# A change to a kernel

A Trainium2 kernel in Tile for eight cores. Each change is traced through the code before it is run; then its result is given, and at the end why.

## The inputs

From the reference program:

~~~python
kernel_name = 'mk_conv_preact_d2_conv_nchw512_ab1c07'
_drawn_inputs = setup_float32
def setup_float32(seed: int = 0):
    np.random.seed(seed)
    _w = jnp.asarray
    def _rec_inputs():
        import jax
        import jax.numpy as jnp
        _gk = jax.random.key(0)
        x = -0.0002928 + 1 * jax.random.normal(jax.random.fold_in(_gk, 1), (8, 512, 32, 32), jnp.float32)
        return x
    x = _rec_inputs()
    def _L0_conv_setup():
        import jax, jax.numpy as jnp
        import numpy as np
        DIM = 512
        NUM_HEADS = 8
        KEY_DIM = 64
        VALUE_DIM = 64
        key = jax.random.key(0)
        k1, k2, k3, k4, k5 = jax.random.split(key, 5)
        s = DIM ** (-0.5)
        x = jax.random.normal(k1, (8, DIM, 32, 32), dtype=jnp.float32)
        query_proj = jax.random.normal(k2, (NUM_HEADS, KEY_DIM, DIM), dtype=jnp.float32) * s
        key_proj = jax.random.normal(k3, (DIM, KEY_DIM), dtype=jnp.float32) * s
        value_proj = jax.random.normal(k4, (DIM, VALUE_DIM), dtype=jnp.float32) * s
        out_proj = jax.random.normal(k5, (DIM, NUM_HEADS, VALUE_DIM), dtype=jnp.float32) * s
        return {'x': x, 'query_proj': query_proj, 'key_proj': key_proj, 'value_proj': value_proj, 'out_proj': out_proj}
    _L0_conv_all = _L0_conv_setup()
    _L0_conv_in = {k: v for k, v in _L0_conv_all.items() if k in ('query_proj', 'key_proj', 'value_proj', 'out_proj', )}
    del _L0_conv_all
    def _L1_conv_setup():
        import jax, jax.numpy as jnp
        import numpy as np
        key = jax.random.key(0)
        k1, k2, k3, k4, k5 = jax.random.split(key, 5)
        B, Cin, H, W = (64, 512, 28, 28)
        Cout, Rout, Rin, KH, KW = (512, 128, 128, 3, 3)
        scale = 0.05
        return {'x': jax.random.normal(k1, (B, Cin, H, W), dtype=jnp.float32), 'first_factor': jax.random.normal(k2, (Rin, Cin), dtype=jnp.float32) * scale, 'core_tensor': jax.random.normal(k3, (Rout, Rin, KH, KW), dtype=jnp.float32) * scale, 'last_factor': jax.random.normal(k4, (Cout, Rout), dtype=jnp.float32) * scale, 'bias': jax.random.normal(k5, (Cout,), dtype=jnp.float32) * scale}
    _L1_conv_all = _L1_conv_setup()
    _L1_conv_in = {k: v for k, v in _L1_conv_all.items() if k in ('first_factor', 'core_tensor', 'last_factor', 'bias', )}
    del _L1_conv_all
    return {
        "x": x,
        "L0_conv_query_proj": _L0_conv_in["query_proj"],
        "L0_conv_key_proj": _L0_conv_in["key_proj"],
        "L0_conv_value_proj": _L0_conv_in["value_proj"],
        "L0_conv_out_proj": _L0_conv_in["out_proj"],
        "L1_conv_first_factor": _L1_conv_in["first_factor"],
        "L1_conv_core_tensor": _L1_conv_in["core_tensor"],
        "L1_conv_last_factor": _L1_conv_in["last_factor"],
        "L1_conv_bias": _L1_conv_in["bias"],
    }
def setup_float32(seed=0):
    import zlib
    import numpy as np
    out = dict(_drawn_inputs(seed))
    spreads = {}
    factors = {}
    for name, (base, spread) in spreads.items():
        noise = np.random.default_rng([zlib.crc32(name.encode()), seed]).standard_normal(out[name].shape)
        drawn = base * np.exp(spread * noise) if base else spread * noise
        out[name] = jnp.asarray(drawn.astype(out[name].dtype))
    for name, factor in factors.items():
        out[name] = (out[name] * factor).astype(out[name].dtype)
    return out
def setup_inputs():
    return {k: jnp.asarray(v).astype(jnp.bfloat16) for k, v in setup_float32(0).items()}
~~~

## The kernel

This version passes the check below.

~~~python
import numpy as np
import ml_dtypes
import concourse.bass as bass
import concourse.tile as tile
from concourse import mybir
from concourse.libnrt import (
    PhysicalAddress,
    get_dma_mask_from_physical,
    logical_to_physical_core_id,
)
F32 = mybir.dt.float32
BF16 = mybir.dt.bfloat16
ACT = mybir.ActivationFunctionType
ALU = mybir.AluOpType
def input_shard_spec():
    return {"x": (("core_a", "core_b", "hbm"), None, None, None)}
def kernel(tc: tile.TileContext, ins: dict, outs: list) -> None:
    nc = tc.nc
    out = outs[0]
    x = ins["x"][0].rearrange("(t p) h w -> p t (h w)", p=128)
    wq = ins["L0_conv_query_proj"].rearrange("h k d -> (h k) d").rearrange("(c p) d -> p c d", p=128)
    wk = ins["L0_conv_key_proj"].rearrange("(t p) k -> p t k", p=128)
    wv = ins["L0_conv_value_proj"].rearrange("(t p) k -> p t k", p=128)
    wo = ins["L0_conv_out_proj"].rearrange("d h v -> d (h v)").rearrange("(t p) e -> p t e", p=128)
    ff = ins["L1_conv_first_factor"]
    core = ins["L1_conv_core_tensor"].rearrange("p q a b -> p q (a b)")
    lf = ins["L1_conv_last_factor"].rearrange("(t p) r -> p t r", p=128)
    bias = ins["L1_conv_bias"].rearrange("(t p) -> p t", p=128)
    ident_np = np.eye(128, dtype=np.float32).astype(ml_dtypes.bfloat16)
    group_np = np.kron(np.eye(8), np.full((16, 16), 1.0 / 16)).astype(np.float32)
    ident_d = nc.inline_tensor(ident_np, name="ident_c")
    group_d = nc.inline_tensor(group_np, name="group_c")
    with (
        tc.tile_pool(name="const", bufs=1) as cp,
        tc.tile_pool(name="pp", bufs=3) as pp,
        tc.tile_pool(name="small", bufs=4) as sp,
        tc.tile_pool(name="psS", bufs=2, space=bass.MemoryType.PSUM) as psS,
        tc.tile_pool(name="psO", bufs=1, space=bass.MemoryType.PSUM) as psO,
        tc.tile_pool(name="psM", bufs=2, space=bass.MemoryType.PSUM) as psM,
    ):
        fixed = tc.manual_schedule(engines={mybir.EngineType.PE})
        fixed.__enter__()
        nc.scalar.preload_act_table_set("natural_log_exp_and_others")
        res = cp.tile([128, 8, 4, 1024], BF16, name="res")
        collective = tc.collective(replica_groups=[list(range(8))], shared_outs=[res[:]], sems=4)
        cc_ = collective.__enter__()
        x_sb = cp.tile([128, 4, 1024], BF16, name="x_sb")
        for t in range(4):
            nc.sync.dma_start(out=x_sb[:, t, :], in_=x[:, t, :])
        ident = cp.tile([128, 128], BF16, name="ident")
        nc.scalar.dma_start(out=ident[:], in_=ident_d[:, :])
        group = cp.tile([128, 128], F32, name="group")
        nc.scalar.dma_start(out=group[:], in_=group_d[:, :])
        wq_n = cp.tile([128, 4, 512], BF16, name="wq_n")
        nc.scalar.dma_start(out=wq_n[:], in_=wq)
        wkk = cp.tile([128, 4, 128], BF16, name="wkk")
        nc.scalar.dma_start(out=wkk[:, :, 0:64], in_=wk)
        nc.scalar.dma_start(out=wkk[:, :, 64:128], in_=wk)
        wv_n = cp.tile([128, 4, 64], BF16, name="wv_n")
        nc.scalar.dma_start(out=wv_n[:], in_=wv)
        wo_n = cp.tile([128, 4, 512], BF16, name="wo_n")
        nc.sync.dma_start(out=wo_n[:], in_=wo)
        ff_n = cp.tile([128, 512], BF16, name="ff_n")
        nc.sync.dma_start(out=ff_n[:], in_=ff[:, :])
        core_n = cp.tile([128, 128, 9], BF16, name="core_n")
        nc.sync.dma_start(out=core_n[:], in_=core)
        lf_n = cp.tile([128, 4, 128], BF16, name="lf_n")
        nc.sync.dma_start(out=lf_n[:], in_=lf)
        bias_b = cp.tile([128, 4], BF16, name="bias_b")
        with nc.allow_non_contiguous_dma(reason="512 bias words"):
            nc.sync.dma_start(out=bias_b[:], in_=bias)
        bias_sb = cp.tile([128, 4], F32, name="bias_sb")
        nc.vector.tensor_copy(out=bias_sb[:], in_=bias_b[:])
        eps = cp.tile([128, 1], F32, name="eps")
        nc.vector.memset(eps[:], 1e-5)
        rpad = cp.tile([128, 34, 34], BF16, name="rpad")
        nc.gpsimd.memset(rpad[:], 0.0)
        v_sb = cp.tile([128, 8, 65], BF16, name="v_sb")
        nc.gpsimd.memset(v_sb[:], 1.0)
        shift = cp.tile([128, 1], F32, name="shift")
        nc.vector.memset(shift[:], 0.0)
        def group_norm_coeffs(stats, k, name):
            ps = psM.tile([128, k, 2], F32, name="ps_" + name, tag="m")
            nc.tensor.matmul(ps[:], lhsT=group[:], rhs=stats, start=True, stop=True)
            g = sp.tile([128, k, 2], F32, name="g_" + name)
            nc.vector.tensor_copy(out=g[:], in_=ps[:])
            var = sp.tile([128, k], F32, name="var_" + name)
            nc.vector.tensor_tensor(out=var[:], in0=g[:, :, 0], in1=g[:, :, 0], op=ALU.mult)
            nc.vector.tensor_tensor(out=var[:], in0=g[:, :, 1], in1=var[:], op=ALU.subtract)
            scale = sp.tile([128, k], F32, name="scale_" + name)
            nc.scalar.activation(out=scale[:], in_=var[:], func=ACT.Ln, bias=eps[:])
            nc.scalar.activation(out=scale[:], in_=scale[:], func=ACT.Exp, scale=-0.5)
            nbias = sp.tile([128, k], F32, name="nbias_" + name)
            nc.vector.scalar_tensor_tensor(
                out=nbias[:], in0=g[:, :, 0], scalar=-1.0, in1=scale[:], op0=ALU.mult, op1=ALU.mult
            )
            return scale, nbias
        def channel_stats(stats, t, src_halves, name):
            bn = sp.tile([128, 2, 6], F32, name="bn_" + name)
            for j in range(2):
                nc.vector.bn_stats(out=bn[:, j, :], in_=src_halves[j])
            mv = sp.tile([128, 2], F32, name="mv_" + name)
            nc.vector.bn_aggr(out=mv[:], in_=bn[:])
            nc.vector.tensor_copy(out=stats[:, t, 0:1], in_=mv[:, 0:1])
            nc.vector.scalar_tensor_tensor(
                out=stats[:, t, 1:2], in0=mv[:, 0:1], scalar=mv[:, 0:1], in1=mv[:, 1:2],
                op0=ALU.mult, op1=ALU.add,
            )
        wqT = cp.tile([128, 4, 512], BF16, name="wqT")
        for t in range(4):
            pt = psM.tile([128, 512], BF16, name="pt", tag="m")
            for c in range(4):
                nc.tensor.transpose(pt[:, c * 128:(c + 1) * 128], wq_n[:, c, t * 128:(t + 1) * 128], ident[:])
            nc.scalar.copy(out=wqT[:, t, :], in_=pt[:])
        stats1 = cp.tile([128, 4, 2], F32, name="stats1")
        for t in range(4):
            channel_stats(stats1, t, [x_sb[:, t, 0:512], x_sb[:, t, 512:1024]], "a")
        scale1, nbias1 = group_norm_coeffs(stats1[:], 4, "a")
        xn = cp.tile([128, 4, 1024], BF16, name="xn")
        for t in range(4):
            nc.vector.tensor_scalar(
                out=xn[:, t, :], in0=x_sb[:, t, :], scalar1=scale1[:, t:t + 1], scalar2=nbias1[:, t:t + 1],
                op0=ALU.mult, op1=ALU.add,
            )
        kk = cp.tile([128, 1024], BF16, name="kk")
        for j in range(2):
            pk = psM.tile([128, 512], F32, name="pk", tag="m")
            for t in range(4):
                nc.tensor.matmul(pk[:], lhsT=wkk[:, t, :], rhs=xn[:, t, j * 512:(j + 1) * 512], start=t == 0, stop=t == 3)
            nc.vector.tensor_copy(out=kk[:, j * 512:(j + 1) * 512], in_=pk[:])
        q_sb = cp.tile([128, 4, 1024], BF16, name="q_sb")
        def project_q(c, j):
            pq = psM.tile([128, 512], F32, name="pq", tag="m")
            for t in range(4):
                nc.tensor.matmul(
                    pq[:], lhsT=wqT[:, t, c * 128:(c + 1) * 128], rhs=xn[:, t, j * 512:(j + 1) * 512],
                    start=t == 0, stop=t == 3,
                )
            nc.vector.tensor_copy(out=q_sb[:, c, j * 512:(j + 1) * 512], in_=pq[:])
        project_q(0, 0)
        project_q(1, 0)
        pv = psM.tile([128, 8, 64], F32, name="pv", tag="m")
        for m in range(8):
            for t in range(4):
                nc.tensor.matmul(
                    pv[:, m, :], lhsT=xn[:, t, m * 128:(m + 1) * 128], rhs=wv_n[:, t, :], start=t == 0, stop=t == 3
                )
        nc.vector.tensor_copy(out=v_sb[:, :, 0:64], in_=pv[:])
        woT = cp.tile([128, 4, 512], BF16, name="woT")
        ffT = cp.tile([128, 4, 128], BF16, name="ffT")
        lfT = cp.tile([128, 4, 128], BF16, name="lfT")
        coreT = cp.tile([128, 9, 128], BF16, name="coreT")
        def transposed_weights(which):
            if which < 4:
                c = which
                pt = psM.tile([128, 512], BF16, name="ptw", tag="m")
                for t in range(4):
                    nc.tensor.transpose(pt[:, t * 128:(t + 1) * 128], wo_n[:, t, c * 128:(c + 1) * 128], ident[:])
                nc.vector.tensor_copy(out=woT[:, c, :], in_=pt[:])
            elif which == 4:
                pt = psM.tile([128, 512], BF16, name="ptf", tag="m")
                for t in range(4):
                    nc.tensor.transpose(pt[:, t * 128:(t + 1) * 128], ff_n[:, t * 128:(t + 1) * 128], ident[:])
                nc.vector.tensor_copy(out=ffT[:].rearrange("p t r -> p (t r)"), in_=pt[:])
            elif which == 5:
                pt = psM.tile([128, 512], BF16, name="ptl", tag="m")
                for t in range(4):
                    nc.tensor.transpose(pt[:, t * 128:(t + 1) * 128], lf_n[:, t, :], ident[:])
                nc.vector.tensor_copy(out=lfT[:].rearrange("p t r -> p (t r)"), in_=pt[:])
            else:
                first = (which - 6) * 3
                pt = psM.tile([128, 384], BF16, name="ptc", tag="m")
                for i in range(3):
                    nc.tensor.transpose(pt[:, i * 128:(i + 1) * 128], core_n[:, :, first + i], ident[:])
                nc.vector.tensor_copy(
                    out=coreT[:, first:first + 3, :].rearrange("p a q -> p (a q)"), in_=pt[:]
                )
        x1 = cp.tile([128, 4, 1024], BF16, name="x1")
        xn2 = cp.tile([128, 4, 1024], BF16, name="xn2")
        stats2 = cp.tile([128, 4, 2], F32, name="stats2")
        rpart = cp.tile([128, 1024], F32, name="rpart")
        steps = [(u, g, m) for u in range(4) for g in range(2) for m in range(8)]
        scores = {}
        later = {}
        def emit_scores(s):
            u, g, m = s
            ps = psS.tile([128, 2, 512], F32, name="ps")
            for cc in range(2):
                for e in range(2):
                    nc.tensor.matmul(
                        ps[:, e, cc * 256:(cc + 1) * 256],
                        lhsT=kk[e * 64:(e + 1) * 64, m * 128:(m + 1) * 128],
                        rhs=q_sb[e * 64:(e + 1) * 64, 2 * g + cc, u * 256:(u + 1) * 256], start=True, stop=True,
                    )
            scores[s] = ps
        def at_step(n, fn, *args):
            later.setdefault(min(n, len(steps)), []).append((fn, args))
        def run_later(n):
            for fn, args in later.pop(n, []):
                fn(*args)
        def transpose_o(o_sb, oT, g):
            pt = psM.tile([128, 512], BF16, name="pto", tag="m")
            for cc in range(2):
                for i in range(2):
                    nc.tensor.transpose(
                        pt[:, (cc * 2 + i) * 128:(cc * 2 + i + 1) * 128], o_sb[:, cc * 2 + i, :, :].rearrange("p e v -> p (e v)"), ident[:]
                    )
            nc.vector.tensor_copy(out=oT[:, 2 * g:2 * g + 2, :].rearrange("p c n -> p (c n)"), in_=pt[:])
        def project_out(oT, u, par):
            px = psM.tile([128, 512], F32, name="px", tag="m")
            for c in range(4):
                nc.tensor.matmul(px[:], lhsT=oT[:, c, par::2], rhs=woT[:, c, :], start=c == 0, stop=c == 3)
            cols = slice(par * 512, (par + 1) * 512)
            nc.vector.tensor_tensor(out=x1[:, u, cols], in0=px[:], in1=x_sb[:, u, cols], op=ALU.add)
        def norm2(u):
            channel_stats(stats2, u, [x1[:, u, 0:512], x1[:, u, 512:1024]], "b")
            scale2, nbias2 = group_norm_coeffs(stats2[:, u:u + 1, :], 1, "b")
            nc.vector.tensor_scalar(
                out=xn2[:, u, :], in0=x1[:, u, :], scalar1=scale2[:, 0:1], scalar2=nbias2[:, 0:1],
                op0=ALU.mult, op1=ALU.add,
            )
        def partial_r(j):
            pr = psM.tile([128, 512], F32, name="prp", tag="m")
            for t in range(3):
                nc.tensor.matmul(pr[:], lhsT=ffT[:, t, :], rhs=xn2[:, t, j * 512:(j + 1) * 512], start=t == 0, stop=t == 2)
            nc.vector.tensor_copy(out=rpart[:, j * 512:(j + 1) * 512], in_=pr[:])
        weights = list(range(9))
        at_step(0, project_q, 2, 0)
        at_step(1, project_q, 3, 0)
        for c in range(4):
            at_step(18 + 2 * c, project_q, c, 1)
        for w in range(9):
            at_step(3 + w + (w > 4), transposed_weights, w)
        at_step(60, partial_r, 0)
        at_step(62, partial_r, 1)
        oT = po = None
        emit_scores(steps[0])
        for n, s in enumerate(steps):
            u, g, m = s
            if m == 0:
                if g == 0:
                    oT = pp.tile([128, 4, 256], BF16, name="oT", bufs=2)
                po = psO.tile([128, 2, 512], F32, name="po")
            p = pp.tile([128, 2, 512], BF16, name="p")
            nc.scalar.activation(out=p[:], in_=scores.pop(s)[:], func=ACT.Exp, bias=shift[:])
            if n + 1 < len(steps):
                emit_scores(steps[n + 1])
            run_later(n)
            for e in range(2):
                for i in range(4):
                    nc.tensor.matmul(
                        po[:, e, i * 65:(i + 1) * 65], lhsT=p[:, e, i * 128:(i + 1) * 128], rhs=v_sb[:, m, :],
                        start=m == 0 and i == 0, stop=m == 7 and i == 3, skip_group_check=True,
                    )
            if m == 7:
                po4 = po[:, :, 0:260].rearrange("p e (i v) -> p e i v", v=65)
                rec = sp.tile([128, 2, 4], F32, name="rec")
                nc.vector.reciprocal(out=rec[:], in_=po4[:, :, :, 64])
                o_sb = pp.tile([128, 4, 2, 64], BF16, name="o_sb", bufs=2)
                nc.vector.tensor_tensor(
                    out=o_sb[:].rearrange("p i e v -> p e i v"), in0=po4[:, :, :, 0:64],
                    in1=rec[:].unsqueeze(3).to_broadcast([128, 2, 4, 64]), op=ALU.mult,
                )
                at_step(n + 2, transpose_o, o_sb, oT, g)
                if g == 1:
                    at_step(n + 4, project_out, oT, u, 0)
                    at_step(n + 5, project_out, oT, u, 1)
                    at_step(n + 8, norm2, u)
        for n in sorted(later):
            run_later(n)
        for j in range(2):
            pr = psM.tile([128, 512], F32, name="pr", tag="m")
            nc.tensor.matmul(pr[:], lhsT=ffT[:, 3, :], rhs=xn2[:, 3, j * 512:(j + 1) * 512], start=True, stop=True)
            nc.vector.tensor_tensor(
                out=rpad[:, 1 + 16 * j:17 + 16 * j, 1:33], in0=pr[:].rearrange("p (a b) -> p a b", b=32),
                in1=rpart[:, j * 512:(j + 1) * 512].rearrange("p (a b) -> p a b", b=32), op=ALU.add,
            )
        y_sb = cp.tile([128, 1024], BF16, name="y_sb")
        for j in range(2):
            py = psM.tile([128, 512], F32, name="py", tag="m")
            for a in range(9):
                dy, dx = a // 3, a % 3
                nc.tensor.matmul(
                    py[:], lhsT=coreT[:, a, :], rhs=rpad[:, 16 * j + dy:16 * j + dy + 16, dx:dx + 32],
                    start=a == 0, stop=a == 8,
                )
            nc.scalar.copy(out=y_sb[:, j * 512:(j + 1) * 512], in_=py[:])
        mine = [cp.tile([128, 1024], BF16, name=f"mine{d}") for d in range(4)]
        for d in range(4):
            for j in range(2):
                pz = psM.tile([128, 512], F32, name="pz", tag="m")
                nc.tensor.matmul(
                    pz[:], lhsT=lfT[:, d, :], rhs=y_sb[:, j * 512:(j + 1) * 512], start=True, stop=True
                )
                nc.vector.scalar_tensor_tensor(
                    out=mine[d][:, j * 512:(j + 1) * 512], in0=pz[:], scalar=bias_sb[:, d:d + 1],
                    in1=x1[:, d, j * 512:(j + 1) * 512], op0=ALU.add, op1=ALU.add,
                )
        fixed.__exit__(None, None, None)
        for d in range(4):
            for arm in tc.SwitchCoreId([mybir.EngineType.Pool, mybir.EngineType.SP, mybir.EngineType.Activation], n=256):
                rank = arm.logical % 8
                base = arm.logical - rank
                phys0 = logical_to_physical_core_id(base, arm.node_id_4)
                if rank == 0:
                    if d == 0:
                        cc_.wait_entry_barrier(synchronizes=[res[:]])
                    total = 0
                    for r in range(1, 8):
                        src = logical_to_physical_core_id(base + r, arm.node_id_4)
                        total += bin(get_dma_mask_from_physical(src, phys0)).count("1")
                    nc.sync.dma_start(
                        out=out[0, d * 128:(d + 1) * 128].rearrange("p h w -> p (h w)"), in_=mine[d][:]
                    )
                    cc_.wait_inc(cc_.sems[d], total, acquire=[res[:, :, d, :]])
                    for r in range(1, 8):
                        eng = nc.sync if r % 2 else nc.scalar
                        eng.dma_start(
                            out=out[r, d * 128:(d + 1) * 128].rearrange("p h w -> p (h w)"),
                            in_=res[:, r, d, :],
                        )
                else:
                    pa = PhysicalAddress.from_phys(phys0)
                    cc_.remote_dma(
                        res[:, rank, d, :], mine[d][:], remote_sem=cc_.sems[d], pid=pa.pnc, routing_id=pa.rid,
                        dma_engine_mask=get_dma_mask_from_physical(arm.pa.phys, phys0),
                    )
        collective.__exit__(None, None, None)
~~~

## The check

Each version is built for the chip and then run in the instruction-level simulator with its race detector on. The run must end, and the outputs must be finite and agree with the reference within bounds. A version can fail by a data race, a semaphore race, a deadlock, NaN or inf, wrong values, a read of memory that it has not written, or a refusal by the build. The simulator fills memory that was never written with NaN and refuses most reads of bytes that still belong to an earlier tile. Tile gives a tile its slot at its first write; tiles of one tag take their slots in the order in which the code first writes them, while other ready work may be reordered; a deadlock over slots is found when the kernel is built.

## Change 1, to the kernel above

~~~diff
--- before.py
+++ after.py
@@ -45,56 +45,41 @@
         collective = tc.collective(replica_groups=[list(range(8))], shared_outs=[res[:]], sems=4)
         cc_ = collective.__enter__()
         x_sb = cp.tile([128, 4, 1024], BF16, name="x_sb")
-        for t in range(4):
+        for t in (0, 2):
             nc.sync.dma_start(out=x_sb[:, t, :], in_=x[:, t, :])
+            nc.scalar.dma_start(out=x_sb[:, t + 1, :], in_=x[:, t + 1, :])
+        wq_n = cp.tile([128, 4, 512], BF16, name="wq_n")
+        nc.sync.dma_start(out=wq_n[:], in_=wq)
         ident = cp.tile([128, 128], BF16, name="ident")
-        nc.scalar.dma_start(out=ident[:], in_=ident_d[:, :])
+        nc.gpsimd.dma_start(out=ident[:], in_=ident_d[:, :])
         group = cp.tile([128, 128], F32, name="group")
-        nc.scalar.dma_start(out=group[:], in_=group_d[:, :])
-        wq_n = cp.tile([128, 4, 512], BF16, name="wq_n")
-        nc.scalar.dma_start(out=wq_n[:], in_=wq)
+        nc.gpsimd.dma_start(out=group[:], in_=group_d[:, :])
         wkk = cp.tile([128, 4, 128], BF16, name="wkk")
-        nc.scalar.dma_start(out=wkk[:, :, 0:64], in_=wk)
-        nc.scalar.dma_start(out=wkk[:, :, 64:128], in_=wk)
+        nc.sync.dma_start(out=wkk[:, :, 0:64], in_=wk)
         wv_n = cp.tile([128, 4, 64], BF16, name="wv_n")
-        nc.scalar.dma_start(out=wv_n[:], in_=wv)
+        nc.sync.dma_start(out=wv_n[:], in_=wv)
         wo_n = cp.tile([128, 4, 512], BF16, name="wo_n")
         nc.sync.dma_start(out=wo_n[:], in_=wo)
         ff_n = cp.tile([128, 512], BF16, name="ff_n")
         nc.sync.dma_start(out=ff_n[:], in_=ff[:, :])
+        lf_n = cp.tile([128, 4, 128], BF16, name="lf_n")
+        nc.sync.dma_start(out=lf_n[:], in_=lf)
         core_n = cp.tile([128, 128, 9], BF16, name="core_n")
         nc.sync.dma_start(out=core_n[:], in_=core)
-        lf_n = cp.tile([128, 4, 128], BF16, name="lf_n")
-        nc.sync.dma_start(out=lf_n[:], in_=lf)
         bias_b = cp.tile([128, 4], BF16, name="bias_b")
         with nc.allow_non_contiguous_dma(reason="512 bias words"):
             nc.sync.dma_start(out=bias_b[:], in_=bias)
-        bias_sb = cp.tile([128, 4], F32, name="bias_sb")
-        nc.vector.tensor_copy(out=bias_sb[:], in_=bias_b[:])
         eps = cp.tile([128, 1], F32, name="eps")
         nc.vector.memset(eps[:], 1e-5)
+        shift = cp.tile([128, 1], F32, name="shift")
+        nc.vector.memset(shift[:], 0.0)
+        v_sb = cp.tile([128, 8, 65], BF16, name="v_sb")
+        nc.gpsimd.memset(v_sb[:, :, 64:65], 1.0)
         rpad = cp.tile([128, 34, 34], BF16, name="rpad")
         nc.gpsimd.memset(rpad[:], 0.0)
-        v_sb = cp.tile([128, 8, 65], BF16, name="v_sb")
-        nc.gpsimd.memset(v_sb[:], 1.0)
-        shift = cp.tile([128, 1], F32, name="shift")
-        nc.vector.memset(shift[:], 0.0)
-        def group_norm_coeffs(stats, k, name):
-            ps = psM.tile([128, k, 2], F32, name="ps_" + name, tag="m")
-            nc.tensor.matmul(ps[:], lhsT=group[:], rhs=stats, start=True, stop=True)
-            g = sp.tile([128, k, 2], F32, name="g_" + name)
-            nc.vector.tensor_copy(out=g[:], in_=ps[:])
-            var = sp.tile([128, k], F32, name="var_" + name)
-            nc.vector.tensor_tensor(out=var[:], in0=g[:, :, 0], in1=g[:, :, 0], op=ALU.mult)
-            nc.vector.tensor_tensor(out=var[:], in0=g[:, :, 1], in1=var[:], op=ALU.subtract)
-            scale = sp.tile([128, k], F32, name="scale_" + name)
-            nc.scalar.activation(out=scale[:], in_=var[:], func=ACT.Ln, bias=eps[:])
-            nc.scalar.activation(out=scale[:], in_=scale[:], func=ACT.Exp, scale=-0.5)
-            nbias = sp.tile([128, k], F32, name="nbias_" + name)
-            nc.vector.scalar_tensor_tensor(
-                out=nbias[:], in0=g[:, :, 0], scalar=-1.0, in1=scale[:], op0=ALU.mult, op1=ALU.mult
-            )
-            return scale, nbias
+        nc.gpsimd.tensor_copy(out=wkk[:, :, 64:128], in_=wkk[:, :, 0:64])
+        bias_sb = cp.tile([128, 4], F32, name="bias_sb")
+        nc.gpsimd.tensor_copy(out=bias_sb[:], in_=bias_b[:])
         def channel_stats(stats, t, src_halves, name):
             bn = sp.tile([128, 2, 6], F32, name="bn_" + name)
             for j in range(2):
@@ -106,82 +91,130 @@
                 out=stats[:, t, 1:2], in0=mv[:, 0:1], scalar=mv[:, 0:1], in1=mv[:, 1:2],
                 op0=ALU.mult, op1=ALU.add,
             )
+        def channel_stats_act(stats, t, src, name):
+            junk = pp.tile([128, 1024], BF16, name="junk_" + name, bufs=1)
+            nc.scalar.activation(
+                out=junk[:], in_=src, func=ACT.Square, scale=1.0 / 32.0, accum_out=stats[:, t, 1:2]
+            )
+            junk2 = pp.tile([128, 1024], BF16, name="junk2_" + name, bufs=1)
+            nc.scalar.activation(
+                out=junk2[:], in_=src, func=ACT.Copy, scale=1.0 / 1024.0, accum_out=stats[:, t, 0:1]
+            )
+        def group_norm_coeffs(stats, k, name):
+            ps = psM.tile([128, k, 2], F32, name="ps_" + name, tag="m")
+            nc.tensor.matmul(ps[:], lhsT=group[:], rhs=stats, start=True, stop=True)
+            mean = sp.tile([128, k], F32, name="mean_" + name)
+            nc.vector.tensor_copy(out=mean[:], in_=ps[:, :, 0])
+            var = sp.tile([128, k], F32, name="var_" + name)
+            nc.vector.tensor_tensor(out=var[:], in0=mean[:], in1=mean[:], op=ALU.mult)
+            nc.vector.tensor_tensor(out=var[:], in0=ps[:, :, 1], in1=var[:], op=ALU.subtract)
+            scale = sp.tile([128, k], F32, name="scale_" + name)
+            nc.scalar.activation(out=scale[:], in_=var[:], func=ACT.Ln, bias=eps[:])
+            nc.scalar.activation(out=scale[:], in_=scale[:], func=ACT.Exp, scale=-0.5)
+            return mean, scale
+        stats1 = cp.tile([128, 4, 2], F32, name="stats1")
+        channel_stats(stats1, 0, [x_sb[:, 0, 0:512], x_sb[:, 0, 512:1024]], "a")
+        channel_stats_act(stats1, 1, x_sb[:, 1, :], "a")
+        for t in (2, 3):
+            channel_stats(stats1, t, [x_sb[:, t, 0:512], x_sb[:, t, 512:1024]], "a")
         wqT = cp.tile([128, 4, 512], BF16, name="wqT")
+        pq16 = psS.tile([128, 4, 512], BF16, name="ps")
         for t in range(4):
-            pt = psM.tile([128, 512], BF16, name="pt", tag="m")
             for c in range(4):
-                nc.tensor.transpose(pt[:, c * 128:(c + 1) * 128], wq_n[:, c, t * 128:(t + 1) * 128], ident[:])
-            nc.scalar.copy(out=wqT[:, t, :], in_=pt[:])
-        stats1 = cp.tile([128, 4, 2], F32, name="stats1")
-        for t in range(4):
-            channel_stats(stats1, t, [x_sb[:, t, 0:512], x_sb[:, t, 512:1024]], "a")
-        scale1, nbias1 = group_norm_coeffs(stats1[:], 4, "a")
+                nc.tensor.transpose(pq16[:, t, c * 128:(c + 1) * 128], wq_n[:, c, t * 128:(t + 1) * 128], ident[:])
+        nc.scalar.copy(out=wqT[:, 0:2, :], in_=pq16[:, 0:2, :])
+        nc.scalar.copy(out=wqT[:, 2:4, :], in_=pq16[:, 2:4, :])
+        mean1, scale1 = group_norm_coeffs(stats1[:], 4, "a")
+        nbias1 = sp.tile([128, 4], F32, name="nbias1")
+        nc.vector.scalar_tensor_tensor(
+            out=nbias1[:], in0=mean1[:], scalar=-1.0, in1=scale1[:], op0=ALU.mult, op1=ALU.mult
+        )
+        woT = cp.tile([128, 4, 512], BF16, name="woT")
+        ffT = cp.tile([128, 4, 128], BF16, name="ffT")
+        lfT = cp.tile([128, 4, 128], BF16, name="lfT")
+        coreT = cp.tile([128, 9, 128], BF16, name="coreT")
+        po16 = psS.tile([128, 4, 512], BF16, name="ps")
+        for c in range(4):
+            for t in range(4):
+                nc.tensor.transpose(po16[:, c, t * 128:(t + 1) * 128], wo_n[:, t, c * 128:(c + 1) * 128], ident[:])
+        nc.scalar.copy(out=woT[:], in_=po16[:])
         xn = cp.tile([128, 4, 1024], BF16, name="xn")
         for t in range(4):
             nc.vector.tensor_scalar(
-                out=xn[:, t, :], in0=x_sb[:, t, :], scalar1=scale1[:, t:t + 1], scalar2=nbias1[:, t:t + 1],
-                op0=ALU.mult, op1=ALU.add,
+                out=xn[:, t, 0:512], in0=x_sb[:, t, 0:512], scalar1=mean1[:, t:t + 1], scalar2=scale1[:, t:t + 1],
+                op0=ALU.subtract, op1=ALU.mult,
+            )
+        for t in range(4):
+            nc.vector.tensor_scalar(
+                out=xn[:, t, 512:1024], in0=x_sb[:, t, 512:1024], scalar1=mean1[:, t:t + 1],
+                scalar2=scale1[:, t:t + 1], op0=ALU.subtract, op1=ALU.mult,
             )
         kk = cp.tile([128, 1024], BF16, name="kk")
-        for j in range(2):
+        q_sb = cp.tile([128, 4, 1024], BF16, name="q_sb")
+        def project_k(j):
             pk = psM.tile([128, 512], F32, name="pk", tag="m")
             for t in range(4):
                 nc.tensor.matmul(pk[:], lhsT=wkk[:, t, :], rhs=xn[:, t, j * 512:(j + 1) * 512], start=t == 0, stop=t == 3)
+                if t < 3:
+                    yield
             nc.vector.tensor_copy(out=kk[:, j * 512:(j + 1) * 512], in_=pk[:])
-        q_sb = cp.tile([128, 4, 1024], BF16, name="q_sb")
+        def project_q_pair(g, u):
+            pq = psM.tile([128, 2, 256], F32, name="pq", tag="m")
+            for i in range(2):
+                for t in range(4):
+                    c = 2 * g + i
+                    nc.tensor.matmul(
+                        pq[:, i, :], lhsT=wqT[:, t, c * 128:(c + 1) * 128], rhs=xn[:, t, u * 256:(u + 1) * 256],
+                        start=t == 0, stop=t == 3,
+                    )
+                    if t % 2 == 1 and (i, t) != (1, 3):
+                        yield
+            nc.vector.tensor_copy(out=q_sb[:, 2 * g:2 * g + 2, u * 256:(u + 1) * 256], in_=pq[:])
         def project_q(c, j):
-            pq = psM.tile([128, 512], F32, name="pq", tag="m")
+            pq = psM.tile([128, 512], F32, name="pqj", tag="m")
             for t in range(4):
                 nc.tensor.matmul(
                     pq[:], lhsT=wqT[:, t, c * 128:(c + 1) * 128], rhs=xn[:, t, j * 512:(j + 1) * 512],
                     start=t == 0, stop=t == 3,
                 )
+                if t < 3:
+                    yield
             nc.vector.tensor_copy(out=q_sb[:, c, j * 512:(j + 1) * 512], in_=pq[:])
-        project_q(0, 0)
-        project_q(1, 0)
-        pv = psM.tile([128, 8, 64], F32, name="pv", tag="m")
-        for m in range(8):
-            for t in range(4):
-                nc.tensor.matmul(
-                    pv[:, m, :], lhsT=xn[:, t, m * 128:(m + 1) * 128], rhs=wv_n[:, t, :], start=t == 0, stop=t == 3
-                )
-        nc.vector.tensor_copy(out=v_sb[:, :, 0:64], in_=pv[:])
-        woT = cp.tile([128, 4, 512], BF16, name="woT")
-        ffT = cp.tile([128, 4, 128], BF16, name="ffT")
-        lfT = cp.tile([128, 4, 128], BF16, name="lfT")
-        coreT = cp.tile([128, 9, 128], BF16, name="coreT")
-        def transposed_weights(which):
-            if which < 4:
-                c = which
-                pt = psM.tile([128, 512], BF16, name="ptw", tag="m")
+        def project_v(half):
+            pv = psM.tile([128, 4, 64], F32, name="pv", tag="m")
+            for i in range(4):
+                m = half * 4 + i
                 for t in range(4):
-                    nc.tensor.transpose(pt[:, t * 128:(t + 1) * 128], wo_n[:, t, c * 128:(c + 1) * 128], ident[:])
-                nc.vector.tensor_copy(out=woT[:, c, :], in_=pt[:])
-            elif which == 4:
-                pt = psM.tile([128, 512], BF16, name="ptf", tag="m")
+                    nc.tensor.matmul(
+                        pv[:, i, :], lhsT=xn[:, t, m * 128:(m + 1) * 128], rhs=wv_n[:, t, :],
+                        start=t == 0, stop=t == 3,
+                    )
+                if i < 3:
+                    yield
+            nc.vector.tensor_copy(out=v_sb[:, half * 4:half * 4 + 4, 0:64], in_=pv[:])
+        def run(gen):
+            for _ in gen:
+                pass
+        def conv_weights(part):
+            if part == 0:
+                pt = psO.tile([128, 9, 128], BF16, name="po")
+                for i in range(9):
+                    nc.tensor.transpose(pt[:, i, :], core_n[:, :, i], ident[:])
+                nc.vector.tensor_copy(out=coreT[:], in_=pt[:])
+            else:
+                src, dst = (ff_n, ffT) if part == 1 else (lf_n, lfT)
+                pt = psM.tile([128, 4, 128], BF16, name="ptw", tag="m")
                 for t in range(4):
-                    nc.tensor.transpose(pt[:, t * 128:(t + 1) * 128], ff_n[:, t * 128:(t + 1) * 128], ident[:])
-                nc.vector.tensor_copy(out=ffT[:].rearrange("p t r -> p (t r)"), in_=pt[:])
-            elif which == 5:
-                pt = psM.tile([128, 512], BF16, name="ptl", tag="m")
-                for t in range(4):
-                    nc.tensor.transpose(pt[:, t * 128:(t + 1) * 128], lf_n[:, t, :], ident[:])
-                nc.vector.tensor_copy(out=lfT[:].rearrange("p t r -> p (t r)"), in_=pt[:])
-            else:
-                first = (which - 6) * 3
-                pt = psM.tile([128, 384], BF16, name="ptc", tag="m")
-                for i in range(3):
-                    nc.tensor.transpose(pt[:, i * 128:(i + 1) * 128], core_n[:, :, first + i], ident[:])
-                nc.vector.tensor_copy(
-                    out=coreT[:, first:first + 3, :].rearrange("p a q -> p (a q)"), in_=pt[:]
-                )
+                    sl = src[:, t * 128:(t + 1) * 128] if part == 1 else src[:, t, :]
+                    nc.tensor.transpose(pt[:, t, :], sl, ident[:])
+                nc.vector.tensor_copy(out=dst[:], in_=pt[:])
+            yield
         x1 = cp.tile([128, 4, 1024], BF16, name="x1")
         xn2 = cp.tile([128, 4, 1024], BF16, name="xn2")
         stats2 = cp.tile([128, 4, 2], F32, name="stats2")
         rpart = cp.tile([128, 1024], F32, name="rpart")
         steps = [(u, g, m) for u in range(4) for g in range(2) for m in range(8)]
         scores = {}
-        later = {}
         def emit_scores(s):
             u, g, m = s
             ps = psS.tile([128, 2, 512], F32, name="ps")
@@ -193,48 +226,67 @@
                         rhs=q_sb[e * 64:(e + 1) * 64, 2 * g + cc, u * 256:(u + 1) * 256], start=True, stop=True,
                     )
             scores[s] = ps
-        def at_step(n, fn, *args):
-            later.setdefault(min(n, len(steps)), []).append((fn, args))
-        def run_later(n):
-            for fn, args in later.pop(n, []):
-                fn(*args)
         def transpose_o(o_sb, oT, g):
             pt = psM.tile([128, 512], BF16, name="pto", tag="m")
             for cc in range(2):
                 for i in range(2):
                     nc.tensor.transpose(
-                        pt[:, (cc * 2 + i) * 128:(cc * 2 + i + 1) * 128], o_sb[:, cc * 2 + i, :, :].rearrange("p e v -> p (e v)"), ident[:]
+                        pt[:, (cc * 2 + i) * 128:(cc * 2 + i + 1) * 128],
+                        o_sb[:, cc * 2 + i, :, :].rearrange("p e v -> p (e v)"), ident[:]
                     )
             nc.vector.tensor_copy(out=oT[:, 2 * g:2 * g + 2, :].rearrange("p c n -> p (c n)"), in_=pt[:])
+            yield
         def project_out(oT, u, par):
             px = psM.tile([128, 512], F32, name="px", tag="m")
             for c in range(4):
                 nc.tensor.matmul(px[:], lhsT=oT[:, c, par::2], rhs=woT[:, c, :], start=c == 0, stop=c == 3)
+                if c < 3:
+                    yield
             cols = slice(par * 512, (par + 1) * 512)
             nc.vector.tensor_tensor(out=x1[:, u, cols], in0=px[:], in1=x_sb[:, u, cols], op=ALU.add)
         def norm2(u):
             channel_stats(stats2, u, [x1[:, u, 0:512], x1[:, u, 512:1024]], "b")
-            scale2, nbias2 = group_norm_coeffs(stats2[:, u:u + 1, :], 1, "b")
+            mean2, scale2 = group_norm_coeffs(stats2[:, u:u + 1, :], 1, "b")
             nc.vector.tensor_scalar(
-                out=xn2[:, u, :], in0=x1[:, u, :], scalar1=scale2[:, 0:1], scalar2=nbias2[:, 0:1],
-                op0=ALU.mult, op1=ALU.add,
-            )
+                out=xn2[:, u, :], in0=x1[:, u, :], scalar1=mean2[:, 0:1], scalar2=scale2[:, 0:1],
+                op0=ALU.subtract, op1=ALU.mult,
+            )
+            yield
         def partial_r(j):
             pr = psM.tile([128, 512], F32, name="prp", tag="m")
             for t in range(3):
                 nc.tensor.matmul(pr[:], lhsT=ffT[:, t, :], rhs=xn2[:, t, j * 512:(j + 1) * 512], start=t == 0, stop=t == 2)
+                if t < 2:
+                    yield
             nc.vector.tensor_copy(out=rpart[:, j * 512:(j + 1) * 512], in_=pr[:])
-        weights = list(range(9))
-        at_step(0, project_q, 2, 0)
-        at_step(1, project_q, 3, 0)
+        queue = []
+        def add_extra(gen, ready=0, deadline=None):
+            queue.append([ready, deadline, gen])
+        def run_extras(n, budget):
+            while queue:
+                ready, deadline, gen = queue[0]
+                due = any(d is not None and d <= n for _, d, _ in queue)
+                if not due and (budget <= 0 or ready > n):
+                    return
+                budget -= 1
+                if next(gen, "end") == "end":
+                    queue.pop(0)
+        run(project_k(0))
+        run(project_q_pair(0, 0))
+        emit_scores(steps[0])
+        emit_scores(steps[1])
+        run(project_v(0))
+        run(project_k(1))
+        add_extra(project_v(1), 0, 2)
+        add_extra(project_q_pair(1, 0), 0, 5)
+        add_extra(conv_weights(1))
+        add_extra(conv_weights(2))
+        add_extra(project_q_pair(0, 1), 0, 13)
+        add_extra(project_q_pair(1, 1), 0, 21)
         for c in range(4):
-            at_step(18 + 2 * c, project_q, c, 1)
-        for w in range(9):
-            at_step(3 + w + (w > 4), transposed_weights, w)
-        at_step(60, partial_r, 0)
-        at_step(62, partial_r, 1)
+            add_extra(project_q(c, 1), 0, 29 if c < 2 else 37)
+        run(conv_weights(0))
         oT = po = None
-        emit_scores(steps[0])
         for n, s in enumerate(steps):
             u, g, m = s
             if m == 0:
@@ -243,9 +295,8 @@
                 po = psO.tile([128, 2, 512], F32, name="po")
             p = pp.tile([128, 2, 512], BF16, name="p")
             nc.scalar.activation(out=p[:], in_=scores.pop(s)[:], func=ACT.Exp, bias=shift[:])
-            if n + 1 < len(steps):
-                emit_scores(steps[n + 1])
-            run_later(n)
+            if n + 2 < len(steps):
+                emit_scores(steps[n + 2])
             for e in range(2):
                 for i in range(4):
                     nc.tensor.matmul(
@@ -261,13 +312,17 @@
                     out=o_sb[:].rearrange("p i e v -> p e i v"), in0=po4[:, :, :, 0:64],
                     in1=rec[:].unsqueeze(3).to_broadcast([128, 2, 4, 64]), op=ALU.mult,
                 )
-                at_step(n + 2, transpose_o, o_sb, oT, g)
+                add_extra(transpose_o(o_sb, oT, g), n + 2)
                 if g == 1:
-                    at_step(n + 4, project_out, oT, u, 0)
-                    at_step(n + 5, project_out, oT, u, 1)
-                    at_step(n + 8, norm2, u)
-        for n in sorted(later):
-            run_later(n)
+                    add_extra(project_out(oT, u, 0), n + 3)
+                    add_extra(project_out(oT, u, 1), n + 4)
+                    add_extra(norm2(u), n + 8)
+                    if u == 2:
+                        add_extra(partial_r(0), n + 12)
+                        add_extra(partial_r(1), n + 13)
+            run_extras(n, 1)
+        run_extras(1000, 1000)
+        assert not queue
         for j in range(2):
             pr = psM.tile([128, 512], F32, name="pr", tag="m")
             nc.tensor.matmul(pr[:], lhsT=ffT[:, 3, :], rhs=xn2[:, 3, j * 512:(j + 1) * 512], start=True, stop=True)
~~~

### Trace

1. Hunks in the diff's order.
   - Loads: `x_sb` is split over sync and scalar, `ident` and `group` move to gpsimd, and `wkk`'s upper half becomes a gpsimd copy. `v_sb` gets a memset of column 64 only. `bias_sb` is copied on gpsimd.
   - Statistics: `channel_stats_act` is new (two `junk` tags in `pp`, `accum_out` into `stats1`). `group_norm_coeffs` returns mean and scale.
   - Weights: `pq16` and `po16` take psS tag `ps`, and `conv_weights(0)` takes psO tag `po`.
   - Projections become generators on psM tag `m`.
   - `later`/`at_step` becomes a FIFO `queue` with ready and deadline, run by `run_extras(n, 1)`.
   - Scores are emitted two steps ahead. `o_sb` (bufs=2), `oT` (bufs=2) and `po` (bufs=1) keep their counts.

2. Loads. Are all bytes of `wkk` and `v_sb` written before use? `wkk[:, :, 0:64]` comes from a DMA and 64:128 from `nc.gpsimd.tensor_copy`, SBUF to SBUF, which is legal for GpSimd. `v_sb` column 64 comes from the memset and 0:64 from `project_v(0)` for m 0..3 and `project_v(1)` for m 4..7. The second has deadline 2, and step 4 is the first to read m=4. These bytes have writers in time.

3. Statistics. Square with scale 1/32 sums x²/1024, and Copy with scale 1/1024 sums x/1024: mean square and mean, as `bn_aggr` plus mean² gives. The accumulator targets are F32. `in0=ps[:, :, 1]` with `in1=var[:]` has one PSUM input, within the Trainium skill's PSUM page limit of one. `(x - mean) * scale` matches the old affine form. `nbias1` is unused and harmless.

4. PSUM sizes. `pq16` is 4·512·2 = 4096 bytes, equal to a score tile of 2·512·4. `conv_weights(0)` needs 9·256 = 2304 bytes of the 4096-byte `po` slot, and slice 8 starts exactly at byte 2048, so no transpose straddles a bank. Banks: 2·2 + 2 + 2 = 8. Without `tag=`, tags follow `name=`: the four `mine{d}` tiles live together in a bufs=1 pool, and their names give them separate tags. So nothing in PSUM grows.

5. psS order: `pq16`, `po16`, scores 0, scores 1. Scores 0 needs `pq16` released by the two ACT copies, and scores 1 needs `po16` released by its copy. Neither copy depends on a later PE instruction. In the loop, scores n+2 waits for the Exp of step n, which needs scores n, a `p` slot and `shift`, set before the loop. No cycle there.

6. Do the deadlines cover the score reads? Step 8 (g=1) is emitted in iteration 6, and `project_q_pair(1, 0)` is due at 5. Step 16 is emitted at 14, due 13. Step 24 is emitted at 22, due 21. Step 32 is emitted at 30, due 29. Step 40 is emitted at 38, due 37. Each is forced by the `due` test before the emission.

7. The queue by hand. Only `queue[0]` ever runs, one `next` per unit of budget, and the closing `next` that returns "end" also costs one. Costs:
   - `project_v(1)`: 3 yields plus the end, 4.
   - Each `project_q_pair`: 4.
   - Each `conv_weights`: 2.
   - Each `project_q`: 4.
   
   The initial queue costs 4 + 4 + 2 + 2 + 4 + 4 + 16 = 36.

8. Trips.
   - n=0 and 1: one unit each. n=2: `project_v(1)` is due, so units 3 and 4 run.
   - n=3 and 4: one each. n=5: `project_q_pair(1, 0)` is due, so units 3 and 4 run.
   - n=6, 7: `conv_weights(1)`. n=8, 9: `conv_weights(2)`.
   - n=10..13: `project_q_pair(0, 1)`, just on its deadline.
   - n=14..17: `project_q_pair(1, 1)`, ahead of 21.
   - n=18..21, 22..25, 26..29, 30..33: `project_q` for c = 0, 1, 2, 3. c=1 ends at 25 (due 29) and c=3 at 33 (due 37), so no further forcing happens.

9. Where does `transpose_o` of step 7 land? `add_extra(transpose_o(o_sb, oT, g), n + 2)` appends behind the four `project_q` generators already queued. Ready=9 does not let it overtake, since `run_extras` looks only at the head. Its first `next`, which emits its transposes, is therefore in iteration 34. In the earlier kernel `at_step(n + 2, ...)` put it at iteration 9.

10. What is held until then? `o_sb` has bufs=2 and is written at n=7, 15, 23 and 31. n=7 takes slot 0 and n=15 takes slot 1. At n=23 the multiply `out=o_sb[:]...` is the first write of a third tile and needs slot 0. The readers of the n=7 tile are the PE transposes of iteration 34, so this VectorE write waits for them.

11. Does PE reach iteration 34 without that write? `po` has bufs=1. At n=24 (u=1, g=1, m=0) a new `po` is made, and its first write is the PE matmul `po[:, e, i * 65:(i + 1) * 65]` of that iteration. It needs the `po` of steps 16..23 released, whose last readers are the reciprocal and the very multiply that fills the third `o_sb`. PE stands under `tc.manual_schedule(engines={mybir.EngineType.PE})`, entered before all of this and left after `mine`, so PE keeps written order: the iteration 24 matmul precedes the iteration 34 transposes.

12. The cycle: `po` matmul at 24 waits for the multiply at 23; the multiply waits for the o_sb slot; the slot waits for `transpose_o` of step 7, emitted at 34; that stands behind the matmul at 24 on PE. Could a forced run pull the transpose forward? Step 8 shows no forced unit after n=5, and even n=24 onwards would be too late, because the multiply at 23 has to be satisfied by PE work emitted before the matmul at 24. Nothing breaks the ring.

13. Remaining places. psM holds one open generator at a time, because the head stays until it ends. `partial_r(0)` is queued after `norm2(2)`, so `xn2` for t 0..2 would be written. `run_extras(1000, 1000)` drains the rest, and the norm of u=3 is queued before it. The collective tail is unchanged.

14. Weighing. Arithmetic, banks and deadlines hold up. The slot cycle among `o_sb`, `po` and the fixed PE order does not depend on timing, and slot deadlocks are found at build, before any data is computed. The forecast is a deadlock, reported while the kernel is being built.

Verdict before the run: it deadlocks (chance of passing: 4 in 100).

### Result

The version deadlocked.

~~~text
concourse.bass_interp.DeadlockException: Deadlock detected!
Tile o_sb_754 (needed by I-755, InstTensorTensor from kernel.py::311) is waiting for a slot of tag 'o_sb' (without tag= or offset=, a tile's tag is its name) of pool 'pp' (bufs=2); all of that tag's slots are held by o_sb_469, o_sb_613.
Tile po_757 (needed by I-765, InstMatmult from kernel.py::302) is waiting for a slot of tag 'po' (without tag= or offset=, a tile's tag is its name) of pool 'psO' (bufs=1); all of that tag's slots are held by po_618.
If the tiles on a line above must be live at the same time, raise bufs= for their tag or give some of them another tag.
Core 0, ins I-766, InstMatmult from kernel.py::302 deadlocked waiting for instruction I-765, InstMatmult from kernel.py::302 to start in instruction I-766
Core 0, ins I-767, InstMatmult from kernel.py::302 deadlocked waiting for instruction I-766, InstMatmult from kernel.py::302 to start in instruction I-767
Core 0, ins I-769, InstMatmult from kernel.py::302 deadlocked waiting for instruction I-767, InstMatmult from kernels/tile_own_1
~~~

## Trying a fix

Steps 9 to 12 found it: o_sb_469 and o_sb_613 are the tiles of steps 7 and 15, o_sb_754 that of step 23, and po_757 stands at iteration 24 behind po_618. The tag needs four slots: then each reused one has its transposes emitted earlier, and the queue stays.

~~~diff
--- before.py
+++ after.py
@@ -308,5 +308,5 @@
                 rec = sp.tile([128, 2, 4], F32, name="rec")
                 nc.vector.reciprocal(out=rec[:], in_=po4[:, :, :, 64])
-                o_sb = pp.tile([128, 4, 2, 64], BF16, name="o_sb", bufs=2)
+                o_sb = pp.tile([128, 4, 2, 64], BF16, name="o_sb", bufs=4)
                 nc.vector.tensor_tensor(
                     out=o_sb[:].rearrange("p i e v -> p e i v"), in0=po4[:, :, :, 0:64],
~~~

The first-in queue emits the transposes of steps 7, 15, 23 and 31 in iterations 34, 36, 48 and 50. The writes that reuse their slots come at 39, 47, 55 and 63, so none waits for later PE work; three slots would still close a ring at 31. oT is safe with two: its third tile is first written after 62, its first last read by 45. The price is 2048 bytes per partition. Untested statistics code is the remaining risk. Chance of passing: 88 in 100.

The patched version passed the check.

The run confirms that four `o_sb` slots break the ring, and that the values the build had hidden agree within bounds; it was not run on a chip. The patch cures the fault for the check and adds no order. It gives up 2048 bytes per partition and leaves the transposes late in the queue. Another place to mend is `run_extras`, which could let a ready `transpose_o` go before unstarted `project_q` generators. "After 62" should read in iteration 62.

## Why change 1 failed

While every slot of its tag is held, a tile's first write waits until one is released, and where PE keeps written order and each such release depends on PE work written behind a PE instruction waiting for that same write, none comes. The slot rule comes from the check's text and the message, the PE order and the emission places from the code. The same `bufs` counts stand in the first passing kernel, where `at_step(n + 2, transpose_o, ...)` freed each `o_sb` two steps after its write.

On a chip. The build stops while the instructions are being ordered, so no program exists and nothing reaches a chip.

The trace in hindsight. The forecast was right. Steps 9 to 12 decided it, resting on the unit count of steps 7 and 8, which holds on a recount.

One list is short: step 10's "is written at n=7, 15, 23 and 31" leaves out 39, 47, 55 and 63; `m == 7` comes eight times in 64 steps. The ring closes at n=23 and 24, so this changes nothing for the verdict, but a slot count for a repair has to cover the later writes too.

The failed build could not test the data values of steps 2 and 3. The patched version leaves those lines unchanged, and its outputs agreed with the reference within bounds.

To carry over. When fixed-step work in a PE stream with manual order becomes a first-in-first-out queue with a per-step budget, count the iteration in which each slot-freeing item is emitted. Where the tiles of a tag are released in the order of their first writes, as the queue releases `o_sb`, the freed slot goes to the tile `bufs` places later in that tag, and this holds for every reuse, not only the first. The freeing PE work must be emitted before the first PE instruction that waits for that later tile's write, directly or, as here, through a PSUM tile that its writer reads.
